# A change to a kernel

A Trainium2 kernel in raw Bass. Each change is traced through the code before it is run; then its result is given, and at the end why.

## The inputs

The reference program's inputs, by name, type and shape:

~~~text
x: float32 [2, 1024, 2048]
ctx_4096: float32 [2, 2048, 2048]
g_xattn: float32 [1]
g_ffn: float32 [1]
L0_xattn_x1_scale: float32 [1]
L0_xattn_x1_zp: float32 [1]
L0_xattn_x2_scale: float32 [1]
L0_xattn_x2_zp: float32 [1]
L0_ffn_U: float32 [2048, 512]
L0_ffn_S: float32 [512]
L0_ffn_V: float32 [2048, 512]
~~~

## The kernel

This version passes the check below. Parts that the changes do not touch are left out, as marked.

~~~python
import concourse.bass as bass
from concourse import mybir
from contextlib import ExitStack
def gated_block_program(nc, x, ctx_in, params, U_t, S, V, out):
    f32, bf16, f16 = mybir.dt.float32, mybir.dt.bfloat16, mybir.dt.float16
    i32, u8 = mybir.dt.int32, mybir.dt.uint8
    ALU, ACT, AX = mybir.AluOpType, mybir.ActivationFunctionType, mybir.AxisListType
    P = 128
    NB, SEQ, D = x.shape
    RANK = V.shape[1]
    KT = D // P
    RT = RANK // P
    W = 512
    HW = 1024
    NQ = D // W
    TB = SEQ // P
    NT = NB * TB
    CK = 2
    CQ = KT // CK
    CB = NQ * CQ
    KS = CQ - 1
    R = 4
    G = 3
# ... lines 24 to 37 left out
    es = ExitStack()
    with es:
        def sb(name, shape, dt):
# ... lines 41 to 62 stand in the diff
        st1 = sb("st1", [P, NQ, 6], f32)
        st2 = sb("st2", [P, R, NQ, 6], f32)
        ln1 = sb("ln1", [P, 2, 10], f32)
        ln2 = sb("ln2", [P, 2, 10], f32)
        r1p = sb("r1p", [P, R, NQ], f32)
        bvec = sb("bvec", [P, R, 2], f32)
        ssq = sb("ssq", [P, 8 + 2 * NQ], f32)
# ... lines 70 to 72 left out
        bank = [es.enter_context(nc.psum_tensor(f"bank{i}", [P, W], f32)) for i in range(8)]
        hs, hT = hbuf[:, 0, :, :], hbuf[:, 1, :, :]
        x_u8 = qn[:, HW:D].bitcast(u8)
        s_all = corr[:, 3 * W:3 * W + RANK]
        v_raw = u_hl[:, :, :, :, :].rearrange("p n r a w -> p (n r) (a w)").bitcast(f32)
        junk = hT.rearrange("p k w -> p (k w)").bitcast(bf16)
        flat2 = lambda a: a.rearrange("p a w -> p (a w)")
        v_room = v_hl[:, :, :, :].rearrange("p k a w -> p k (a w)").bitcast(f32)
# ... lines 81 to 91 stand in the diff
                   (flat2(stage[:, 0, :, :]), flat2(stage[:, 1, :, :])),
                   (flat2(u8r[:, 0:4, :]).bitcast(f32), flat2(u8r[:, 4:8, :]).bitcast(f32))]
        u_half = lambda n, i: u_homes[n][i]
        u_raw = lambda n, r: u_homes[n][r // 2][:, r % 2 * W:(r % 2 + 1) * W]
        (C_R1, C_R2, C_C1, C_C2, C_NC1, C_NC2, _, C_F2, C_TG1, C_TG2, C_AF1, C_AF2, C_A, C_AFF,
# ... lines 97 to 101 left out
        x_in = [[sem(f"x_in{i}_{n}") for n in range(NQ)] for i in range(R)]
# ... lines 103 to 105 left out
        spare_in = {k: sem(f"spare_in_{k}") for k in ("xn", "qn", "corr0", "corr1")}
        v_in = [sem(f"v_in{i}") for i in range(CQ)]
        u_in = [sem(f"u_in{n}") for n in range(NQ)]
        qT_in = sem("qT_in")
        xT_in = [sem(f"xT_in{g}") for g in range(2)]
        hT_in = sem("hT_in")
        hT_written = sem("hT_written")
# ... lines 113 to 119 stand in the diff
        tanh_ready = sem("tanh_ready")
        small = sem("small")
        ratio_ready = sem("ratio_ready")
# ... lines 123 to 126 left out
        ctx_u8_dve = sem("ctx_u8_dve")
        ctx_u8_pool = sem("ctx_u8_pool")
        q2_pool = sem("q2_pool")
# ... lines 130 to 135 stand in the diff
        root1_ready = sem("root1_ready")
        var2_ready = sem("var2_ready")
# ... lines 138 to 142 left out
        t_written = sem("t_written")
        t_read = sem("t_read")
        x1_row = sem("x1_row")
        x1_pre = sem("x1_pre")
        s1_done = sem("s1_done")
        x1_ready = sem("x1_ready")
        st2_ready = sem("st2_ready")
        xn_ready = sem("xn_ready")
        xs_hi = sem("xs_hi")
        xs_lo = sem("xs_lo")
        mm3_half = sem("mm3_half")
# ... lines 154 to 166 left out
        xq = lambda t, n: ring[:, t % R, n * W:(n + 1) * W]
        MIXED = [(6, 0), (6, 1), (7, 0), (6, 2), (6, 3), (7, 1), (7, 2), (7, 3)]
        unit = lambda t, n: G * n + t if t < G else 6 * NQ + MIXED.index((t, n)) if t in (6, 7) else NQ * t + n
# ... lines 170 to 172 left out
        on_dve = lambda c: c in WHOLE or CQ <= c < CB and c % 2 == 1
        act_u8 = lambda c: c + 1 - sum(i <= c for i in WHOLE + POOL_WHOLE)
        dve_count = lambda c: sum(on_dve(i) for i in range(c + 1))
        pool_count = lambda c: c + 1 - dve_count(c)
        unit_bank = lambda t, n: bank[4 * (n % 2) + t] if t < G else bank[(unit(t, n) - NQ * G) % 3]
        colsum_bank = lambda b, n: bank[4 * (n % 2) + 3] if b == 0 else bank[(0, 1, 3, 4)[n]]
        h_bank = lambda u: bank[3 + u % 2]
# ... lines 180 to 186 stand in the diff
        q2_chunk = lambda c: flat2(q2[:, c % CB // CQ, CK * (c % CQ):CK * (c % CQ) + CK, :])
        KORD = [[12, 13, 14, 15, 8, 9, 10, 11], [0, 1, 2, 3, 4, 5, 6, 7]]
        VORD = [k // 2 for g in KORD for k in g[::2]]
        VP = KT // 2
# ... lines 191 to 196 stand in the diff
        for c in range(CB):
            SPOT[c] = (stages[c % NST], stage_in[c % NST], c - NST)
        pair = lambda a: a.rearrange("p (a w) -> p a w", a=CK)
        PLACES = {"stage0": (stage0, stage_in[8]), "stage1": (stage1, stage_in[9]),
                  "xn": (pair(xn[:, :]), spare_in["xn"]), "qn": (pair(qn[:, :].bitcast(f32)), spare_in["qn"]),
                  "corr0": (pair(corr[:, 0:HW]), spare_in["corr0"]), "corr1": (pair(corr[:, HW:D]), spare_in["corr1"])}
# ... lines 203 to 216 left out
        def _(pool):
            def op2(c):
# ... lines 219 to 228 left out
                if b > 0:
                    pool.wait_ge(s1_done, unit(TB * b - 1, n) + 1)
                nc.gpsimd.tensor_scalar(q2_chunk(c), u8r[:, c % NU8, :], C_NC2, 1.0, ALU.add, ALU.mult)\
                    .then_inc(q2_pool, 1)
            def pre_row(t):
                pool.wait_ge(q_u8, part_count(t))
                pool.wait_ge(row_ready, t + 1)
                nc.gpsimd.tensor_scalar(xt(t), xt(t), bvec[:, t % R, 1:2], 1.0, ALU.add, ALU.mult).then_inc(x1_row, 1)
            def pre(t, n):
# ... lines 238 to 251 stand in the diff
            for n in range(NQ - 1):
                for i, c in enumerate(range(CQ * (n + 1), CQ * (n + 2), 2)):
                    op2(c)
                    if n == 0 and i < G:
                        pre_row(i)
                for t in range(G):
                    pre(t, n)
            for t in range(G):
                pre(t, NQ - 1)
            for t in range(G, NT):
# ... lines 262 to 273 stand in the diff
                        pre(t, n)
                elif t == 6:
# ... lines 276 to 280 left out
        def _(sp):
            def load_x(t, n):
                if t >= R:
                    sp.wait_ge(y_stored[t % R][n], 16 * (t // R))
                sp.dma_start(xq(t, n), x_rows[t * P:(t + 1) * P, n * W:(n + 1) * W]).then_inc(x_in[t % R][n], 16)
            def load_chunk(c):
                b, n, i = chunk(c)
                if c >= NST and c - NST in WHOLE:
                    sp.wait_ge(ctx_u8_dve, WHOLE.index(c - NST) + 1)
                elif c >= NST and c - NST in POOL_WHOLE:
                    sp.wait_ge(ctx_u8_pool, POOL_WHOLE.index(c - NST) + 1)
                elif c >= NST:
                    sp.wait_ge(ctx_u8, act_u8(c - NST))
                sp.dma_start(SPOT[c][0], ctx_k[b, :, CK * i:CK * i + CK, n * W:(n + 1) * W]).then_inc(SPOT[c][1], 16)
            def load_v(j):
# ... lines 296 to 302 stand in the diff
                sp.dma_start_transpose(qT_of(t), qn[:, :]).then_inc(qT_in, 16)
            def x_transpose_half(u, g):
                sp.wait_ge(xs_hi, 2 * u + g + 1)
                sp.wait_ge(xs_lo, 2 * u + g + 1)
                if u >= 1:
                    sp.wait_ge(mm3_half, 2 * (u - 1) + g + 1)
                else:
                    sp.wait_ge(s1_done, S1_END(G - 1))
                sp.dma_start_transpose(xT[:, g, :, :, :].rearrange("p a k w -> p (a k) w"),
                                       flat2(xs[:, g, :, :])).then_inc(xT_in[g], 16)
            def x_transpose(u):
                x_transpose_half(u, 0)
                x_transpose_half(u, 1)
            def h_transpose(u):
                sp.wait_ge(h_hi, u + 1)
# ... lines 318 to 325 stand in the diff
            def store(u, n):
                if NQ * u + n == NQ * NT - 1:
                    for h in range(2):
                        o = n * W + h * W // 2
                        sp.wait_ge(y_ready, NQ * NT + h)
                        sp.dma_start(out_rows[u * P:(u + 1) * P, o:o + W // 2], ring[:, u % R, o:o + W // 2])\
                            .then_inc(y_stored[u % R][n], 16)
                    return
                sp.wait_ge(y_ready, NQ * u + n + 1)
                sp.dma_start(out_rows[u * P:(u + 1) * P, n * W:(n + 1) * W], xq(u, n)).then_inc(y_stored[u % R][n], 16)
            def turn(u, h=True, x=None, x_last=None):
# ... lines 337 to 422 left out
            for n in range(NQ):
                store(4, n)
            for n in range(NQ):
                load_x(8, n)
            h_transpose(6)
            turn(5, False)
            q_transpose(8)
            h_transpose(7)
# ... lines 431 to 448 stand in the diff
        @block.tensor
        def _(pe):
            def q_pieces(t, h):
# ... lines 452 to 461 stand in the diff
                    pe.wait_ge(q2_dve, dve_count(c))
                else:
                    pe.wait_ge(q2_pool, pool_count(c))
            def colsum(n, k0=0, k1=KT):
                if k0 == 0 and n >= 2:
                    pe.wait_ge(corr_ready, n - 1)
# ... lines 468 to 479 stand in the diff
                else:
                    pe.wait_ge(h_hi, TB - 1 + n - 2)
                    pe.wait_ge(h_lo, TB - 1 + n - 2)
                for a in range(CK):
                    mm = nc.tensor.matmul(colsum_bank(1, n)[:, :], ones_h[:, :], k_sums(n)[:, a * W:(a + 1) * W],
                                          start=(a == 0), stop=(a == CK - 1))
                mm.then_inc(colsum_done, 1)
            def s1_part(t, n, k0=0, k1=KT):
                i = unit(t, n)
                if k0 == 0:
                    if t < G:
                        if n == 0:
                            pe.wait_ge(t_read, 2 * t + 1)
                        if n >= 2:
                            pe.wait_ge(x1_ready, unit(t, n - 2) + 1)
                    else:
                        if n == 0:
                            pe.wait_ge(qT_in, 16 * (t - G + 1))
                        if i < NQ * G + 3:
                            pe.wait_ge(x1_ready, unit(i - NQ * G, 2) + 1)
                        else:
                            pe.wait_ge(x1_ready, i - 2)
                        if t == TB and n == 0:
                            pe.wait_ge(corr_ready, 2 * NQ - 1)
                for k in range(k0, k1):
                    if t < G and n == 0 and k == KT // 2:
                        pe.wait_ge(t_read, 2 * t + 2)
                    mm = nc.tensor.matmul(unit_bank(t, n)[:, :], qT_of(t)[:, k, :], q2[:, n, k, :],
                                          start=(k == 0), stop=(k == KT - 1))
                if k1 == KT:
                    mm.then_inc(s1_done, 1)
# ... lines 511 to 516 stand in the diff
                elif u == 1:
                    pe.wait_ge(x1_ready, unit(0, NQ - 1) + 1)
                    pe.wait_ge(norm_ready, 1)
# ... lines 520 to 526 left out
                for g in range(2):
# ... lines 528 to 537 left out
                    for a, k in enumerate(KORD[g]):
                        if u == 0 and a % 2 == 0:
                            pe.wait_ge(split_lo, VORD.index(k // 2) + 1)
                        mm = nc.tensor.matmul(h_bank(u)[:, :], xT[:, g, 0, k % 8, :], v_hl[:, k, 1, :],
                                              start=False, stop=(g == 1 and a == 7))
                    mm.then_inc(mm3_half, 1)
            def x_pieces(g):
                pe.wait_ge(xs_hi, 2 * X_PE + g + 1)
                pe.wait_ge(xs_lo, 2 * X_PE + g + 1)
                for half in range(2):
                    if 2 * g + half < 3:
                        pe.wait_ge(x1_ready, S1_END(TB - 1) - (2, 1, 0)[2 * g + half])
                    else:
# ... lines 551 to 566 stand in the diff
                    pe.wait_ge(hT_copied, H_PE.index(u) + 1)
                else:
                    pe.wait_ge(hT_in, 16 * h_dma(u))
                for n in range(NQ):
                    i = NQ * u + n
                    if i < 2:
                        pe.wait_ge(x1_ready, unit(1 + i, NQ - 1) + 1)
# ... lines 574 to 578 left out
                    if u == 0:
                        pe.wait_ge(split_hi, VP + RT * (n + 1))
                    t_hi, t_lo = hT_of(u)[:, 0:RT, :], hT_of(u)[:, RT:2 * RT, :]
                    if i == NQ * NT - 1:
                        for h in range(2):
# ... lines 584 to 586 left out
                            dst, w = y_bank(i + h)[:, o:o + W // 2], u_hl[:, n, :, :, o:o + W // 2]
# ... lines 588 to 590 left out
                            for r in range(RT):
                                mm = nc.tensor.matmul(dst, t_hi[:, r, :], w[:, r, 1, :], start=False, stop=(r == RT - 1))
# ... lines 593 to 597 left out
                    for r in range(RT):
                        if u == 0:
                            pe.wait_ge(split_lo, VP + RT * n + r + 1)
                        mm = nc.tensor.matmul(y_bank(i)[:, :], t_hi[:, r, :], u_hl[:, n, r, 1, :],
                                              start=False, stop=(r == RT - 1))
                    mm.then_inc(y_done, 1)
            def norm_sums(g):
                c0, c1 = 8 * g, 8 * g + 8
                pe.wait_ge(sq_done, c1)
                if g == 0:
                    pe.wait_ge(corr_ready, NQ - 1)
                    dst = bank[3][:, c0:c1]
                else:
                    pe.wait_ge(corr_ready, NQ)
                    dst = bank[7][:, c0:c1]
# ... lines 613 to 673 left out
            mm4(7)
            s1_part(8, 0)
            colsum_of_sums(3)
            for n in range(1, NQ):
# ... lines 678 to 689 stand in the diff
            def op1(c):
                act.wait_ge(SPOT[c][1], LANDED[c])
                if c >= NU8 and c < CB or c >= CB + NU8:
                    if on_dve(c - NU8):
                        act.wait_ge(q2_dve, dve_count(c - NU8))
                    else:
                        act.wait_ge(q2_pool, pool_count(c - NU8))
# ... lines 697 to 708 left out
            def op2(t):
                if t < G:
                    for h in range(2):
                        act.wait_ge(q_u8, part_count(t, h))
                        if h == 1:
                            act.wait_ge(qn_ready, part_count(t, 0))
                        nc.scalar.activation(qn[:, h * HW:(h + 1) * HW], x_u8[:, h * HW:(h + 1) * HW], ACT.Identity,
                                             bias=C_NC1, accum_out=r1p[:, t % R, h:h + 1]).then_inc(qn_ready, 1)
                else:
                    act.wait_ge(q_u8, part_count(t))
                    if t >= R:
                        act.wait_ge(row_ready, t - R + 1)
                    nc.scalar.activation(qn[:, :], x_u8, ACT.Identity, bias=C_NC1,
                                         accum_out=r1p[:, t % R, 0:1]).then_inc(qn_ready, 1)
# ... lines 723 to 729 stand in the diff
            def root2(u):
                act.wait_ge(var2_ready, u + 1)
                nc.scalar.activation(ln2[:, u % 2, 3:4], ln2[:, u % 2, 1:2], ACT.Sqrt, bias=C_EPS).then_inc(root2_ready, 1)
            def weight_root(g):
                w0, w1 = GROUPS[g]
                act.wait_ge(norm_total, g + 1)
                nc.scalar.activation(wsc[:, 1, w0:w1], wsc[:, 0, w0:w1], ACT.Sqrt).then_inc(norm_root, 1)
# ... lines 737 to 742 stand in the diff
                    act.wait_ge(xT_in[g], 16 * x_dma(u - 1))
                nc.scalar.activation(xs[:, g, 0, :], xhalf(u, g), ACT.Identity, bias=bias, scale=scale).then_inc(xs_hi, 1)
            def x_hi(u):
                x_hi_half(u, 0)
                x_hi_half(u, 1)
            def hid_hi(u):
                act.wait_ge(mm3_half, 2 * u + 2)
                if u - 1 in H_PE:
                    act.wait_ge(hT_written, H_PE.index(u - 1) + 1)
                elif u > 0:
                    act.wait_ge(hT_in, 16 * h_dma(u - 1))
                else:
                    act.wait_ge(s1_done, S1_END(G - 1))
                nc.scalar.activation(hs[:, 0:RT, :].rearrange("p k w -> p (k w)"), h_bank(u)[:, :], ACT.Copy, scale=HS)\
                    .then_inc(h_hi, 1)
# ... lines 758 to 921 left out
            hid_hi(7)
            stream(30, 32)
            root1(9)
            for n in range(NQ - 1):
                column_correction(1, n)
            op2(9)
# ... lines 928 to 946 stand in the diff
            smalls = [0]
            def step(ins):
# ... lines 949 to 976 left out
            def sums1(t):
                for n in range(NQ):
                    dve.wait_ge(x_in[t % R][n], 16 * (t // R + 1))
                    ins = nc.vector.bn_stats(st1[:, n, :], xq(t, n))
                ins.then_inc(st_done, 1)
            def variance1(t):
                mean, var, neg, _, half_var = [ln1[:, t % 2, i:i + 1] for i in range(5)]
                dve.wait_ge(st_done, t + 1)
                nc.vector.bn_aggr(ln1[:, t % 2, 0:2], st1[:, :, :]).then_inc(var1_ready, 1)
                dve.wait_ge(var1_ready, t + 1)
                early(ts(neg, mean, -1.0, None, ALU.mult))
                early(ts(half_var, var, EPS, -0.5, ALU.add, ALU.mult))
            def quantise(t):
# ... lines 990 to 995 left out
                step(ts(bias, neg, scale, P_Z1, ALU.mult, ALU.add))
                if 0 < t <= G:
                    dve.wait_ge(t_written, 2 * t)
                elif t > G:
                    dve.wait_ge(qT_in, 16 * (t - G))
                if t == R:
# ... lines 1002 to 1007 stand in the diff
                           ALU.mult, ALU.add).then_inc(q_u8, 1)
                else:
                    ts(x_u8, xt(t), scale, bias, ALU.mult, ALU.add).then_inc(q_u8, 1)
            def row_correction(t):
                dve.wait_ge(qn_ready, part_count(t))
                if t >= R:
                    dve.wait_ge(x1_row, t - R + 1)
                if t < G:
                    ins = ts(bvec[:, t % R, 1:2], r1p[:, t % R, 0:1], r1p[:, t % R, 1:2], C_AF2, ALU.add, ALU.mult)
                else:
                    ins = ts(bvec[:, t % R, 1:2], r1p[:, t % R, 0:1], C_AF2, None, ALU.mult)
                ins.then_inc(row_ready, 1)
            def op2(c):
                if c in WHOLE:
                    dve.wait_ge(SPOT[c][1], LANDED[c])
                    if c >= NU8:
                        dve.wait_ge(q2_dve, dve_count(c - NU8))
                    ts(u8r[:, c % NU8, :], flat2(SPOT[c][0]), C_R2, P_Z2, ALU.mult, ALU.add).then_inc(ctx_u8_dve, 1)
                    dve.wait_ge(ctx_u8_dve, WHOLE.index(c) + 1)
                else:
                    dve.wait_ge(ctx_u8, act_u8(c))
                ts(q2_chunk(c), u8r[:, c % NU8, :], C_NC2, None, ALU.add).then_inc(q2_dve, 1)
            def x1_unit(t, n):
                i = unit(t, n)
                dve.wait_ge(x1_pre, i + 1)
                dve.wait_ge(s1_done, i + 1)
                stt(xq(t, n), unit_bank(t, n)[:, :], C_A, xq(t, n), ALU.mult, ALU.add).then_inc(x1_ready, 1)
                dve.wait_ge(x1_ready, i + 1)
                nc.vector.bn_stats(st2[:, t % R, n, :], xq(t, n)).then_inc(st2_ready, 1)
# ... lines 1037 to 1045 stand in the diff
                dve.wait_ge(var2_ready, u + 1)
                early(ts(neg, mean, -1.0, None, ALU.mult))
                early(ts(half_var, var, EPS, -0.5, ALU.add, ALU.mult))
            def scale2(u):
# ... lines 1050 to 1055 left out
                ts(bias, neg, scale, None, ALU.mult).then_inc(ln2_ready, 1)
            def stats2(u):
                variance2(u)
                scale2(u)
            def x_lo_half(u, g):
                mean, scale = ln2[:, u % 2, 0:1], ln2[:, u % 2, 8:9]
                if 2 * u + g > 0:
                    dve.wait_ge(xs_lo, 2 * u + g)
                if u == TB and g == 0:
                    dve.wait_ge(colsum_done, 2 * NQ)
                if u == 6 and g == 0:
                    dve.wait_ge(ctx_u8, act_u8(XN_CHUNK))
                ts(xn[:, :], xhalf(u, g), mean, scale, ALU.subtract, ALU.mult).then_inc(xn_ready, 1)
                dve.wait_ge(xn_ready, 2 * u + g + 1)
                dve.wait_ge(xs_hi, 2 * u + g + 1)
                tt(xs[:, g, 1, :], xn[:, :], xs[:, g, 0, :], ALU.subtract).then_inc(xs_lo, 1)
            def x_lo(u):
                x_lo_half(u, 0)
                x_lo_half(u, 1)
# ... lines 1075 to 1080 left out
            def hid_lo(u):
                dve.wait_ge(h_hi, u + 1)
                flat = lambda a: a.rearrange("p k w -> p (k w)")
                stt(flat(hs[:, RT:2 * RT, :]), h_bank(u)[:, :], HS, flat(hs[:, 0:RT, :]), ALU.mult, ALU.subtract)\
                    .then_inc(h_lo, 1)
# ... lines 1086 to 1098 left out
            def y_unit(u, n):
                i = NQ * u + n
                if i == NQ * NT - 1:
                    for h in range(2):
                        o = h * W // 2
                        dve.wait_ge(y_done, i + 1 + h)
                        stt(xq(u, n)[:, o:o + W // 2], y_bank(i + h)[:, o:o + W // 2], cy[:, n:n + 1],
                            xq(u, n)[:, o:o + W // 2], ALU.mult, ALU.add).then_inc(y_ready, 1)
                    return
                dve.wait_ge(y_done, i + 1)
                stt(xq(u, n), y_bank(i)[:, :], cy[:, n:n + 1], xq(u, n), ALU.mult, ALU.add).then_inc(y_ready, 1)
            def y_units(u):
                for n in range(NQ):
                    y_unit(u, n)
# ... lines 1113 to 1301 left out
            y_unit(7, 2)
            row_correction(9)
            y_unit(7, 3)
            sums1(10)
            variance1(10)
# ... lines 1307 to 1340 stand in the diff
    import numpy as _np
    import concourse.bacc as _bacc
# ... lines 1343 to 1346 left out
    S = _np.asarray(inputs['L0_ffn_S'])
# ... lines 1348 to 1361 left out
~~~

## The check

Each version is built for the chip and then run in the instruction-level simulator with its race detector on. The run must end, and the outputs must be finite and agree with the reference within bounds. A version can fail by a data race, a semaphore race, a deadlock, NaN or inf, wrong values, a read of memory that it has not written, or a refusal by the build. The simulator fills memory that was never written with NaN and refuses most reads of bytes that still belong to an earlier tile. The race detector takes semaphore waits and drains, with what follows from them, as order. Queue order serves between TensorE's matmuls and transposes, except in the row-tile case below; on another engine it does not order a compute instruction's write after an earlier compute instruction's read, whatever the distance. It also counts as data races, when nothing orders them, two engines on one PSUM bank and 32-partition quadrant, reads included; two matmuls from different row tiles of one tiling mode into one bank and quadrant; and two Pool instructions in which different Q7 cores both read or both write the same 16 partitions, the cores being counted from each operand's start partition. A wait on an engine's compute instruction covers its earlier compute instructions. Most reads of SBUF or PSUM bytes last written under another tensor's name are refused, padding included.

## Change 1, to the kernel above

~~~diff
--- before.py
+++ after.py
@@ -41,22 +41,21 @@
             return es.enter_context(nc.sbuf_tensor(name, shape, dt))
         def sem(name):
             return es.enter_context(nc.semaphore(name))
-        q2 = sb("q2", [P, NQ, KT, W], bf16)
+        q2 = sb("q2", [P, NQ, KT, W], f16)
         v_hl = sb("v_hl", [P, KT, 2, W], f16)
         u_hl = sb("u_hl", [P, NQ, RT, 2, W], f16)
         ring = sb("ring", [P, R, D], f32)
         corr = sb("corr", [P, D], f32)
-        qn = sb("qn", [P, D], bf16)
-        qT = sb("qT", [P, 2, KT, P], bf16)
+        qn = sb("qn", [P, D], f16)
+        qT = sb("qT", [P, 2, KT, P], f16)
         xn = sb("xn", [P, HW], f32)
         xs = sb("xs", [P, 2, 2, HW], f16)
         xT = sb("xT", [P, 2, 2, KT // 2, P], f16)
         hbuf = sb("hbuf", [P, 2, 2 * RT, P], f16)
         stage = sb("stage", [P, 2, CK, W], f32)
         u8r = sb("u8r", [P, NU8, CK * W], u8)
-        ident_b = sb("ident_b", [P, P], bf16)
+        ident = sb("ident", [P, P], f16)
         ones_f = sb("ones_f", [P, P], f32)
-        ones_b = sb("ones_b", [P, P], bf16)
         ones_h = sb("ones_h", [P, P], f16)
         par = sb("par", [P, 6 + RT], f32)
         const = sb("const", [P, 24], f32)
@@ -81,11 +80,11 @@
         q2_room = q2[:, :, :, :].rearrange("p n k w -> p n (k w)").bitcast(f32)\
             .rearrange("p n (s a w) -> p n s a w", s=4, a=CK)
         stages = [v_room[:, CK * i:CK * i + CK, :] for i in range(8)] + [stage[:, i, :, :] for i in range(2)]
-        xT_q = lambda g: xT[:, g, :, :, :].rearrange("p a k w -> p (a k) w").bitcast(bf16)
+        xT_q = lambda g: xT[:, g, :, :, :].rearrange("p a k w -> p (a k) w")
         q_in = {0: qT[:, 1, :, :], 1: xT_q(0), 2: xT_q(1)}
         qT_of = lambda t: q_in[t] if t < G else qT[:, (t + 1) % 2, :, :]
-        h_home = {5: qT[:, 1, 0:2 * RT, :].bitcast(f16), 7: qT[:, 0, 0:2 * RT, :].bitcast(f16),
-                  NT - 1: qT[:, 1, 0:2 * RT, :].bitcast(f16)}
+        h_home = {5: qT[:, 1, 0:2 * RT, :], 7: qT[:, 0, 0:2 * RT, :],
+                  NT - 1: qT[:, 1, 0:2 * RT, :]}
         hT_of = lambda u: h_home.get(u, hT)
         u_homes = [(qn[:, :].bitcast(f32), flat2(qT[:, 1, :, :]).bitcast(f32)),
                    (flat2(v_raw[:, 3 * NQ:3 * NQ + 2, :]), flat2(v_raw[:, 3 * NQ + 2:KT, :])),
@@ -113,7 +112,6 @@
         hT_copied = sem("hT_copied")
         xT_written = sem("xT_written")
         xT_copied = sem("xT_copied")
-        ident_free = sem("ident_free")
         y_stored = [[sem(f"y_stored{i}_{n}") for n in range(NQ)] for i in range(R)]
         setup_ready = sem("setup_ready")
         ident_ready = sem("ident_ready")
@@ -130,6 +128,12 @@
         q2_dve = sem("q2_dve")
         colsum_done = sem("colsum_done")
         k_summed = sem("k_summed")
+        t_made = sem("t_made")
+        t1_made = sem("t1_made")
+        t4_made = sem("t4_made")
+        s_made = sem("s_made")
+        p_done = sem("p_done")
+        p_read = sem("p_read")
         corr_ready = sem("corr_ready")
         st_done = sem("st_done")
         var1_ready = sem("var1_ready")
@@ -180,7 +184,6 @@
         x_dma = lambda u: u + 1 - (u > X_PE)
         x_bank = lambda g, half: bank[(2 * g + half) % 3]
         h_dma = lambda u: u + 1 - sum(v <= u for v in H_PE)
-        ident_h = ident_b[:, :].bitcast(f16)
         y_bank = lambda i: bank[5 + i % 3]
         k_sums = lambda n: xn[:, 0:W].bitcast(f16) if n == 0 else xs[:, n // 3, (n - 1) % 2, :]
         chunk = lambda c: (c // CB, c % CB // CQ, c % CQ)
@@ -191,6 +194,24 @@
         GROUPS = ((0, 1), (1, NQ + 1))
         xhalf = lambda t, g: ring[:, t % R, (1 - g) * HW:(2 - g) * HW]
         S1_END = lambda t: unit(t, NQ - 1) + 1
+        PAIRS = [(t, t + 1) for t in range(TB + 2, NT, 2)]
+        KH = KT // 2
+        first_of = {a: p for p, (a, _) in enumerate(PAIRS)}
+        second_of = {b: p for p, (_, b) in enumerate(PAIRS)}
+        P1, P2, P6, P5, P7, P3, P4 = range(7)
+        NP = 7
+        pdone = lambda q, k: NP * q + k + 1
+        pbank = lambda q, k: bank[({P2: 2, P5: 1, P3: 1}.get(k, 0) - q) % 3]
+        a_part = lambda t, h: qT_of(t)[:, KH * h:KH * h + KH, :]
+        b_part = lambda n, h: q2[:, n, KH * h:KH * h + KH, :]
+        s_room = [xn[:, 0:W].bitcast(f16), qn[:, 0:HW], xn[:, W:HW].bitcast(f16), qn[:, HW:D]]
+        s_part = lambda i: s_room[i].rearrange("p (k w) -> p k w", k=KH)
+        t2_room = [stage[:, :, :, :].rearrange("p s a w -> p (s a w)").bitcast(f16),
+                   flat2(u8r[:, :, :]).bitcast(f16)]
+        t1_room = xT[:, :, :, :, :].rearrange("p g a k w -> p (g a k w)")
+        t4_room = xs[:, :, :, :].rearrange("p g a w -> p (g a w)")
+        t_part = lambda room: room.rearrange("p (k w) -> p k w", k=KH)
+        k_piece = lambda flat, c, size: flat[:, c * size:(c + 1) * size]
         stage0, stage1 = stages[8:10]
         room = [q2_room[:, 3, i, :, :] for i in range(4)]
         SPOT, used = {}, {}
@@ -238,14 +259,13 @@
                 pool.wait_ge(x1_row, t + 1)
                 pool.wait_ge(corr_ready, NQ * (t // TB) + n + 1)
                 nc.gpsimd.tensor_tensor(xq(t, n), xq(t, n), corr[:, n * W:(n + 1) * W], ALU.add).then_inc(x1_pre, 1)
-            nc.gpsimd.memset(ident_b[:, :], 0.0).then_inc(setup_ready, 1)
+            nc.gpsimd.memset(ident[:, :], 0.0).then_inc(setup_ready, 1)
             nc.gpsimd.memset(ones_f[:, :], 1.0).then_inc(setup_ready, 1)
-            nc.gpsimd.memset(ones_b[:, :], 1.0).then_inc(setup_ready, 1)
+            nc.gpsimd.memset(ones_h[:, :], 1.0).then_inc(setup_ready, 1)
             nc.gpsimd.memset(C_EPS, EPS).then_inc(setup_ready, 1)
             pool.wait_ge(setup_ready, 4)
-            nc.gpsimd.affine_select(out=ident_b[:, :], in_=ident_b[:, :], compare_op=ALU.not_equal, fill=1.0,
+            nc.gpsimd.affine_select(out=ident[:, :], in_=ident[:, :], compare_op=ALU.not_equal, fill=1.0,
                                     base=0, pattern=[[-1, P]], channel_multiplier=1).then_inc(ident_ready, 1)
-            nc.gpsimd.memset(ones_h[:, :], 1.0).then_inc(setup_ready, 1)
             for c in range(CQ):
                 if not on_dve(c):
                     op2(c)
@@ -262,12 +282,6 @@
                 if t == TB:
                     for c in range(CB, 2 * CB):
                         op2(c)
-                if t == G:
-                    pool.wait_ge(t_written, 2 * G)
-                    nc.gpsimd.memset(ident_h, 0.0).then_inc(ident_free, 1)
-                    pool.wait_ge(ident_free, 1)
-                    nc.gpsimd.affine_select(out=ident_h, in_=ident_h, compare_op=ALU.not_equal, fill=1.0, base=0,
-                                            pattern=[[-1, P]], channel_multiplier=1).then_inc(ident_ready, 1)
                 if t not in (6, 7):
                     pre_row(t)
                     for n in range(NQ):
@@ -296,7 +310,9 @@
                 sp.dma_start(v_raw[:, 2 * j:2 * j + 2, :], V_k[:, 2 * j:2 * j + 2, :]).then_inc(v_in[j], 16)
             def q_transpose(t):
                 sp.wait_ge(qn_ready, part_count(t))
-                if t > G:
+                if t >= PAIRS[1][0]:
+                    sp.wait_ge(p_done, 2 * NP * ((t - PAIRS[0][0]) // 2))
+                elif t > G:
                     sp.wait_ge(s1_done, S1_END(t - 2 if t > G + 1 else 0))
                 if t in (TB, TB + 1):
                     sp.wait_ge(y_done, NQ * (6 if t == TB else 8))
@@ -318,8 +334,10 @@
                 sp.wait_ge(h_lo, u + 1)
                 if u == 0:
                     sp.wait_ge(sq_done, 16)
-                if u in h_home:
-                    sp.wait_ge(s1_done, S1_END({7: 7, NT - 1: NT - 2}[u]))
+                if u == NT - 1:
+                    sp.wait_ge(p_done, 2 * NP * len(PAIRS))
+                elif u in h_home:
+                    sp.wait_ge(s1_done, S1_END(u))
                 elif u >= 1:
                     sp.wait_ge(y_done, NQ * {6: 5, 8: 7}.get(u, u))
                 sp.dma_start_transpose(hT_of(u), hs.rearrange("p k w -> p (k w)")).then_inc(hT_in, 16)
@@ -431,18 +449,52 @@
             turn(6, False)
             q_transpose(9)
             turn(7, False)
+            def stores(u):
+                for n in range(NQ):
+                    store(u, n)
+            def loads(t):
+                for n in range(NQ):
+                    load_x(t, n)
             q_transpose(10)
             x_transpose(8)
             x_transpose(9)
             h_transpose(8)
-            for u in range(TB, NT - 2):
-                if u + 3 < NT:
-                    q_transpose(u + 3)
-                x_transpose(u + 2)
-                turn(u)
-            h_transpose(NT - 1)
-            turn(NT - 2, False)
-            turn(NT - 1, False)
+            q_transpose(11)
+            for n in range(NQ):
+                store(8, n)
+                load_x(12, n)
+            h_transpose(9)
+            for a, b in PAIRS:
+                more = b + 2 < NT
+                x_transpose_half(a, 0)
+                x_transpose_half(a, 1)
+                store(a - 1, 0)
+                store(a - 1, 1)
+                if more:
+                    load_x(b + 2, 0)
+                store(a - 1, 2)
+                store(a - 1, 3)
+                if more:
+                    load_x(b + 2, 1)
+                x_transpose_half(b, 0)
+                if more:
+                    load_x(b + 2, 2)
+                    load_x(b + 2, 3)
+                x_transpose_half(b, 1)
+                if more:
+                    q_transpose(a + 2)
+                h_transpose(a)
+                if more:
+                    q_transpose(b + 2)
+                else:
+                    h_transpose(b)
+                for n in range(NQ):
+                    store(a, n)
+                    if a + 4 < NT:
+                        load_x(a + 4, n)
+                if more:
+                    h_transpose(b)
+            stores(NT - 1)
             for i in range(R):
                 for n in range(NQ):
                     sp.wait_ge(y_stored[i][n], 16 * (NT // R + (i == R - 1 and n == NQ - 1)))
@@ -452,10 +504,10 @@
                 if t == 2:
                     pe.wait_ge(t_read, h + 1)
                 pe.wait_ge(qn_ready, part_count(t, h))
-                dst = bank[4 + 2 * (t % 2) + h][:, :].bitcast(bf16)
+                dst = bank[4 + 2 * (t % 2) + h][:, :].bitcast(f16)
                 for k in range(8):
                     mm = nc.tensor.transpose(dst[:, k * P:(k + 1) * P], qn[:, (8 * h + k) * P:(8 * h + k + 1) * P],
-                                             ident_b[:, :])
+                                             ident[:, :])
                 mm.then_inc(t_written, 1)
             def need_chunk(c):
                 if on_dve(c):
@@ -468,12 +520,11 @@
                 for k in range(k0, k1):
                     if k % CK == 0:
                         need_chunk(CQ * n + k // CK)
-                    mm = nc.tensor.matmul(colsum_bank(0, n)[:, :], ones_b[:, :], q2[:, n, k, :],
+                    mm = nc.tensor.matmul(colsum_bank(0, n)[:, :], ones_h[:, :], q2[:, n, k, :],
                                           start=(k == 0), stop=(k == KT - 1))
                 if k1 == KT:
                     mm.then_inc(colsum_done, 1)
             def colsum_of_sums(n):
-                pe.wait_ge(setup_ready, 5)
                 pe.wait_ge(k_summed, KS * (n + 1))
                 if n < 2:
                     pe.wait_ge(xT_copied, 4)
@@ -511,6 +562,49 @@
             def s1(t):
                 for n in range(NQ):
                     s1_part(t, n)
+            def product(q, k):
+                p, j = divmod(q, 2)
+                a, b = PAIRS[p]
+                n0, n1 = 2 * j, 2 * j + 1
+                left, right = {P1: (a_part(a, 0), b_part(n0, 0)), P5: (s_part(0), t_part(t1_room)),
+                               P6: (s_part(1), t_part(t2_room[j])), P3: (s_part(2), b_part(n1, 1)),
+                               P7: (s_part(3), b_part(n1, 0)), P2: (a_part(a, 1), b_part(n0, 1)),
+                               P4: (a_part(b, 1), t_part(t4_room))}[k]
+                if k == P1:
+                    pe.wait_ge(qT_in, 16 * (b - G + 1))
+                    if q == 0:
+                        pe.wait_ge(x1_ready, S1_END(a - 1))
+                    else:
+                        pe.wait_ge(p_read, pdone(q - 1, P2))
+                elif k == P2:
+                    if q > 0:
+                        pe.wait_ge(p_read, pdone(q - 1, P3))
+                elif k == P6:
+                    pe.wait_ge(s_made, 4 * p + 2)
+                    pe.wait_ge(t_made, 4 * j + 4)
+                    pe.wait_ge(p_read, pdone(q, P1))
+                elif k == P5:
+                    if q > 0:
+                        pe.wait_ge(p_read, pdone(q - 1, P4))
+                elif k == P7:
+                    pe.wait_ge(s_made, 4 * p + 4)
+                    pe.wait_ge(p_read, pdone(q, P6))
+                elif k == P3:
+                    pe.wait_ge(p_read, pdone(q, P5))
+                else:
+                    pe.wait_ge(p_read, pdone(q, P7))
+                for i in range(KH):
+                    if i % 2 == 0 and k == P5:
+                        pe.wait_ge(t1_made, 4 * q + i // 2 + 1)
+                    elif i % 2 == 0 and k == P4:
+                        pe.wait_ge(t4_made, 4 * q + i // 2 + 1)
+                    mm = nc.tensor.matmul(pbank(q, k)[:, :], left[:, i, :], right[:, i, :],
+                                          start=(i == 0 and k in (P1, P2, P5)), stop=(i == KH - 1),
+                                          skip_group_check=k in (P6, P7, P4, P3))
+                mm.then_inc(p_done, 1)
+            def quad(q):
+                for k in range(NP):
+                    product(q, k)
             def mm3(u):
                 if u == 0:
                     pe.wait_ge(corr_ready, NQ - 1)
@@ -551,16 +645,16 @@
                         pe.wait_ge(xT_copied, 1)
                     dst = x_bank(g, half)[:, :].bitcast(f16)
                     for k in range(8):
-                        mm = nc.tensor.transpose(dst[:, k * P:(k + 1) * P], xs[:, g, half, k * P:(k + 1) * P], ident_h)
+                        mm = nc.tensor.transpose(dst[:, k * P:(k + 1) * P], xs[:, g, half, k * P:(k + 1) * P], ident[:, :])
                     mm.then_inc(xT_written, 1)
             def h_pieces(u):
                 if u == H_PE[0]:
-                    pe.wait_ge(ident_ready, 2)
+                    pe.wait_ge(ident_ready, 1)
                 pe.wait_ge(h_hi, u + 1)
                 pe.wait_ge(h_lo, u + 1)
                 dst = h_bank(u)[:, :].bitcast(f16)
                 for k in range(2 * RT):
-                    mm = nc.tensor.transpose(dst[:, k * P:(k + 1) * P], hs[:, k, :], ident_h)
+                    mm = nc.tensor.transpose(dst[:, k * P:(k + 1) * P], hs[:, k, :], ident[:, :])
                 mm.then_inc(hT_written, 1)
             def mm4(u):
                 if u in H_PE:
@@ -678,12 +772,15 @@
                 s1_part(8, n)
             s1(9)
             mm3(8)
-            s1(10)
-            for u in range(TB, NT - 1):
-                mm3(u + 1)
-                mm4(u)
-                if u + 3 < NT:
-                    s1(u + 3)
+            mm3(9)
+            mm4(8)
+            for p, (a, b) in enumerate(PAIRS):
+                quad(2 * p)
+                quad(2 * p + 1)
+                mm4(a - 1)
+                mm3(a)
+                mm3(b)
+                mm4(a)
             mm4(NT - 1)
         @block.scalar
         def _(act):
@@ -723,7 +820,7 @@
             def qT_half(t, h):
                 act.wait_ge(t_written, 2 * t + h + 1)
                 nc.scalar.activation(qT_of(t)[:, 8 * h:8 * h + 8, :].rearrange("p k w -> p (k w)"),
-                                     bank[4 + 2 * (t % 2) + h][:, :].bitcast(bf16), ACT.Copy).then_inc(t_read, 1)
+                                     bank[4 + 2 * (t % 2) + h][:, :].bitcast(f16), ACT.Copy).then_inc(t_read, 1)
             def root1(t):
                 act.wait_ge(var1_ready, t + 1)
                 nc.scalar.activation(ln1[:, t % 2, 3:4], ln1[:, t % 2, 1:2], ACT.Sqrt, bias=C_EPS).then_inc(root1_ready, 1)
@@ -737,6 +834,8 @@
             def x_hi_half(u, g):
                 scale, bias = ln2[:, u % 2, 8:9], ln2[:, u % 2, 9:10]
                 act.wait_ge(ln2_ready, u + 1)
+                if u in first_of and g == 0:
+                    act.wait_ge(p_done, 2 * NP * (first_of[u] + 1))
                 if u - 1 == X_PE:
                     act.wait_ge(xT_written, 2 * g + 2)
                 elif u > 0:
@@ -928,19 +1027,28 @@
             column_correction(1, 3)
             root1(10)
             op2(10)
+            root1(11)
             root2(8)
             x_hi(8)
             root2(9)
             x_hi(9)
             hid_hi(8)
-            for u in range(TB, NT - 1):
-                if u + 2 < NT:
-                    root2(u + 2)
-                    x_hi(u + 2)
-                if u + 3 < NT:
-                    root1(u + 3)
-                    op2(u + 3)
-                hid_hi(u + 1)
+            op2(11)
+            hid_hi(9)
+            for a, b in PAIRS:
+                more = b + 2 < NT
+                root2(a)
+                x_hi(a)
+                root2(b)
+                x_hi(b)
+                if more:
+                    root1(a + 2)
+                    op2(a + 2)
+                hid_hi(a)
+                if more:
+                    root1(b + 2)
+                    op2(b + 2)
+                hid_hi(b)
         @block.vector
         def _(dve):
             ts, stt, tt = nc.vector.tensor_scalar, nc.vector.scalar_tensor_tensor, nc.vector.tensor_tensor
@@ -1002,6 +1110,8 @@
                     dve.wait_ge(split_lo, VP + RT)
                 if t == TB:
                     dve.wait_ge(ctx_u8, act_u8(QN_CHUNK))
+                if t in first_of and first_of[t] > 0:
+                    dve.wait_ge(p_done, pdone(2 * first_of[t] - 1, P7))
                 if t < G:
                     for h in range(2):
                         ts(x_u8[:, h * HW:(h + 1) * HW], ring[:, t % R, h * HW:(h + 1) * HW], scale, bias,
@@ -1037,9 +1147,70 @@
             def x1_units(t, ns):
                 for n in ns:
                     x1_unit(t, n)
+            def t2_and_t3(j):
+                n0, n1 = 2 * j, 2 * j + 1
+                if j == 0:
+                    dve.wait_ge(q2_pool, pool_count(2 * CB - 1))
+                    dve.wait_ge(s1_done, S1_END(PAIRS[0][0] - 1))
+                for c in range(2):
+                    b12, b22 = [k_piece(flat2(b_part(n1, h)), c, 2 * HW) for h in range(2)]
+                    tt(b12, b22, b12, ALU.subtract).then_inc(t_made, 1)
+                for c in range(2):
+                    dve.wait_ge(t_made, 4 * j + c + 1)
+                    tt(k_piece(t2_room[j], c, 2 * HW), k_piece(flat2(b_part(n1, 0)), c, 2 * HW),
+                       k_piece(flat2(b_part(n0, 0)), c, 2 * HW), ALU.add).then_inc(t_made, 1)
+            def t1(q, c0, c1):
+                p, j = divmod(q, 2)
+                for c in range(c0, c1):
+                    if c == 0:
+                        dve.wait_ge(t_made, 4 * j + 4)
+                        if j == 0:
+                            dve.wait_ge(mm3_half, 2 * PAIRS[p][0])
+                        else:
+                            dve.wait_ge(p_done, pdone(q - 1, P5))
+                    tt(k_piece(t1_room, c, HW), k_piece(flat2(b_part(2 * j + 1, 1)), c, HW),
+                       k_piece(t2_room[j], c, HW), ALU.subtract).then_inc(t1_made, 1)
+            def t4(q, c0, c1):
+                p, j = divmod(q, 2)
+                for c in range(c0, c1):
+                    if c == 0:
+                        dve.wait_ge(t_made, 4 * j + 4)
+                        if j == 0:
+                            for g in range(2):
+                                dve.wait_ge(xT_in[g], 16 * x_dma(PAIRS[p][0] - 1))
+                        else:
+                            dve.wait_ge(p_done, pdone(q - 1, P4))
+                    tt(k_piece(t4_room, c, HW), k_piece(flat2(b_part(2 * j, 1)), c, HW),
+                       k_piece(t2_room[j], c, HW), ALU.subtract).then_inc(t4_made, 1)
+            def s_sums(p):
+                a, b = PAIRS[p]
+                A11, A12, A21, A22 = [flat2(a_part(t, h)) for t in (a, b) for h in range(2)]
+                S1, S2, S4, S3 = s_room
+                dve.wait_ge(qT_in, 16 * (b - G + 1))
+                dve.wait_ge(xs_lo, 2 * a)
+                tt(S1, A21, A22, ALU.add).then_inc(s_made, 1)
+                dve.wait_ge(s_made, 4 * p + 1)
+                tt(S2, S1, A11, ALU.subtract).then_inc(s_made, 1)
+                dve.wait_ge(s_made, 4 * p + 2)
+                tt(S4, A12, S2, ALU.subtract).then_inc(s_made, 1)
+                tt(S3, A11, A21, ALU.subtract).then_inc(s_made, 1)
+            def add_product(q, k):
+                p, j = divmod(q, 2)
+                a, b = PAIRS[p]
+                t, n = {P1: (a, 0), P5: (b, 1), P6: (a, 1), P3: (a, 1), P7: (b, 1), P2: (a, 0), P4: (b, 0)}[k]
+                n += 2 * j
+                if k in (P3, P7, P2):
+                    dve.wait_ge(p_read, pdone(q, {P3: P6, P7: P5, P2: P1}[k]))
+                else:
+                    dve.wait_ge(x1_pre, unit(t, n) + 1)
+                dve.wait_ge(p_done, pdone(q, k))
+                stt(xq(t, n), pbank(q, k)[:, :], C_A, xq(t, n), ALU.mult, ALU.add).then_inc(p_read, 1)
+                if k in (P3, P7, P2, P4):
+                    dve.wait_ge(p_read, pdone(q, k))
+                    nc.vector.bn_stats(st2[:, t % R, n, :], xq(t, n)).then_inc(st2_ready, 1)
             def variance2(u):
                 mean, var, neg, _, half_var = [ln2[:, u % 2, i:i + 1] for i in range(5)]
-                dve.wait_ge(st2_ready, S1_END(u))
+                dve.wait_ge(st2_ready, S1_END(u + 1) - 1 if u in first_of else S1_END(u))
                 if u >= 2:
                     dve.wait_ge(xs_hi, 2 * (u - 1))
                 nc.vector.bn_aggr(ln2[:, u % 2, 0:2], st2[:, u % R, :, :]).then_inc(var2_ready, 1)
@@ -1307,34 +1478,88 @@
             quantise(10)
             x1_unit(8, 0)
             row_correction(10)
-            x1_units(8, (1, 2, 3))
+            x1_unit(8, 1)
+            sums1(11)
+            x1_unit(8, 2)
+            variance1(11)
+            x1_unit(8, 3)
             stats2(8)
-            x_lo(8)
-            x1_units(9, range(NQ))
+            x_lo_half(8, 0)
+            x1_unit(9, 0)
+            x_lo_half(8, 1)
+            x1_units(9, (1, 2, 3))
             stats2(9)
             x_lo(9)
+            quantise(11)
             hid_lo(8)
-            x1_units(10, (0, 1))
-            sums1(11)
-            x1_unit(10, 2)
-            for u in range(TB, NT):
-                if u + 2 < NT:
-                    x1_unit(u + 2, 3)
-                    stats2(u + 2)
-                    if u + 3 < NT:
-                        variance1(u + 3)
-                        quantise(u + 3)
-                    x_lo(u + 2)
-                    if u + 3 < NT:
-                        row_correction(u + 3)
-                if u + 1 < NT:
-                    hid_lo(u + 1)
-                y_units(u)
-                if u + 3 < NT:
-                    x1_units(u + 3, (0, 1))
-                    if u + 4 < NT:
-                        sums1(u + 4)
-                    x1_unit(u + 3, 2)
+            t2_and_t3(0)
+            t2_and_t3(1)
+            t4(0, 0, 4)
+            hid_lo(9)
+            y_unit(8, 0)
+            t1(0, 0, 2)
+            y_unit(8, 1)
+            t1(0, 2, 4)
+            s_sums(0)
+            y_unit(8, 2)
+            row_correction(11)
+            y_unit(8, 3)
+            for p, (a, b) in enumerate(PAIRS):
+                q = 2 * p
+                more = b + 2 < NT
+                add_product(q, P1)
+                add_product(q, P2)
+                add_product(q, P6)
+                add_product(q, P5)
+                t1(q + 1, 0, 2)
+                add_product(q, P7)
+                t1(q + 1, 2, 4)
+                add_product(q, P3)
+                add_product(q, P4)
+                q += 1
+                add_product(q, P1)
+                t4(q, 0, 2)
+                add_product(q, P2)
+                t4(q, 2, 4)
+                add_product(q, P6)
+                add_product(q, P5)
+                add_product(q, P7)
+                add_product(q, P3)
+                stats2(a)
+                add_product(q, P4)
+                x_lo(a)
+                y_unit(a - 1, 0)
+                stats2(b)
+                y_unit(a - 1, 1)
+                y_unit(a - 1, 2)
+                x_lo_half(b, 0)
+                y_unit(a - 1, 3)
+                x_lo_half(b, 1)
+                if more:
+                    sums1(a + 2)
+                    variance1(a + 2)
+                    quantise(a + 2)
+                    row_correction(a + 2)
+                    sums1(b + 2)
+                    variance1(b + 2)
+                hid_lo(a)
+                if more:
+                    quantise(b + 2)
+                    t4(q + 1, 0, 4)
+                hid_lo(b)
+                if more:
+                    t1(q + 1, 0, 2)
+                y_unit(a, 0)
+                if more:
+                    t1(q + 1, 2, 4)
+                y_unit(a, 1)
+                if more:
+                    s_sums(p + 1)
+                y_unit(a, 2)
+                if more:
+                    row_correction(b + 2)
+                y_unit(a, 3)
+            y_units(NT - 1)
 _SCALARS = ['L0_xattn_x1_scale', 'L0_xattn_x2_scale', 'L0_xattn_x1_zp', 'L0_xattn_x2_zp', 'g_xattn', 'g_ffn']
 _OUTS = [((2, 1024, 2048), 'float32')]
 def kernel(**inputs):
~~~

### Trace

1. Hunks in order. Buffers: q2, qn, qT and the identity become f16, and ones_b goes. Views: xT_q and h_home lose their casts. Semaphores: ident_free goes; t_made, t1_made, t4_made, s_made, p_done, p_read arrive. Helpers: PAIRS, pbank, and rooms in xn, qn, stage, u8r, xT, xs. Pool: ones_h is memset early and the second identity build goes. SP: new waits in q_transpose and h_transpose, new tail order. PE: `product`, `quad`, new tail. ACT: p_done wait in x_hi_half, new tail. DVE: t2_and_t3, t1, t4, s_sums, add_product, new tail.

2. Sizes. x is 2 x 1024 x 2048, so KT=16, TB=8, NT=16, NQ=4, KH=8. The h bank of 512 columns gives RT=4. PAIRS = (10,11), (12,13), (14,15), q = 0..5. An S part needs 8·128 = 1024 f16: `xn[:, 0:W].bitcast(f16)` and `qn[:, 0:HW]` both give 1024. A T part needs 4096 f16, 8 KiB: stage holds 2·2·512 f32 = 8 KiB, and xT and xs hold 4096 f16 each. u8r is 8 KiB if NU8 = 8. Its value is left out; u_homes uses rows 0:8 and nothing printed uses more.

3. Algebra. T3 = B22−B12 in place, T2 = T3+B11, T1 = B22−T2 = B12−B11, T4' = B21−T2. S1 = A21+A22, S2 = S1−A11, S4 = A12−S2, S3 = A11−A21, and s_room order S1, S2, S4, S3 matches the unpacking. The base bank runs P1, +P6, +P7, +P4; the second runs P5, +P3; the third holds P2. add_product gives (a,0)=P1+P2; (a,1)=(P1+P6)+(P5+P3); (b,1)=P5+(P1+P6+P7); (b,0)=P1+P6+P7+P4'. With A22·T4' sign-flipped these are C11, C12, C22, C21. Correct.

4. Is f16 exact? Centred u8 values are integers if the centre is; its definition is left out. Even at magnitude 255, four terms make 1020, below f16's exact integer limit of 2048. PSUM accumulates in fp32.

5. Flags. P6 starts with start=False on P1's columns. The Trainium skill's PSUM page says bits stay set after the last matmul and that a synchronised mid-group read is allowed, so it adds. P1, P2, P5 start fresh; each has its own bank, so no start clears a live sum.

6. Banks. q=0: base 0, P5/P3 on 1, P2 on 2. q=1: base 2, P5/P3 on 0, P2 on 1. q1 P1 on bank 2 waits `p_read, pdone(q - 1, P2)`; q1 P2 on bank 1 waits P3's read; q1 P5 on bank 0 waits P4's read. Inside a quad, P6 waits P1's read, P7 P6's, P3 P5's, P4 P7's. DVE reads follow p_done in the same order. q=2 has base 1, again the previous P2 bank. q=0 waits x1_ready 40, which drains tile 9 from banks 0-2. y uses 5-7, h uses 3-4. No collision.

7. q2 modified in place: who still reads it? DVE waits s1_done S1_END(9)=40, after every plain S1 matmul. Column sums were consumed by PE before that. `q2_pool, pool_count(2 * CB - 1)` covers the last Pool reads of u8r and, through ctx_u8, ACT's reads of stage. DVE's own batch 0 chunks are waited for by PE's need_chunk, hence by s1_done.

8. xT as T1. t1(0) waits mm3_half 20, so mm3(9) is finished; t1(2) waits 24. j=1 waits P5 of the previous q. x_transpose(10) overwrites xT after xs_hi, and ACT's x_hi waits p_done 14, so both P5 reads are over. Pieces: 1024 columns are two k slices, matching `i // 2`. Counts 4q+1..4q+4 match four pieces per q.

9. xs as T4. t4(0) waits both xT_in for tile 9; those transposes waited on xs_hi and xs_lo. j=1 waits P4 of q−1. x_hi(10) waits p_done 14. Ordered.

10. xn and qn. s_sums waits `xs_lo, 2 * a`: 20, 24, 28, the whole of x_lo(a−1). It waits qT_in 16·9 = 144 for tiles 3..11. x_lo(a) rewrites xn after add_product(q,P4), by which all fourteen products are done. quantise(12) writes the S3 half of qn after p_done 12 = pdone(1,P7); P6 precedes it, so ACT's op2(12) may cover S2. S2 is read by S4 only after s_made 4p+2.

11. qT slots. q_transpose(12) and (13) wait p_done 14, (14) and (15) wait 28. DVE's reads of qT in s_sums are covered since P7 waits s_made 4p+4. h_transpose(15) into slot 1 waits 42. h_transpose(7) keeps S1_END(7).

12. DVE same-engine hazards in add_product: P2, P3, P7 each wait for the first stt into that unit (P1, P6, P5); bn_stats waits for its stt. P1, P6, P5, P4 wait x1_pre of their unit. st2_ready before stats2(10) is 40+4+3 = 47, equal to S1_END(11)−1; stats2(11) needs 48, given after P4.

13. Is there a deadlock before the loop? ACT's root1(11) needs variance1(11), placed before stats2(8). sums1(11) needs tile 11, loaded after store 7. h_transpose(8) needs hid_lo(8), after quantise(11), which needs q_transpose(10), earlier on SP. s_sums(0) needs q_transpose(11), placed before store(8,0). mm4(8) follows mm3(9); y_unit(8,0) follows hid_lo(9). It moves.

14. Loop, first trip. PE's mm4(9) needs h_transpose(9), issued before the loop. stats2(10) needs root2(10), which ACT issues before its p_done wait. SP's store(9,3) needs y_unit(9,3), which follows x_lo_half(11,0); that needs only xT_in of tile 10. x_transpose_half(11,0) needs mm3(10), whose y reads are ahead on DVE. sums1(13) needs load_x(13,3), issued before x_transpose_half(11,1). quantise(13) needs q_transpose(12), ahead of h_transpose(10). hid_hi(11) needs h_transpose(10). s_sums(1) needs q_transpose(13), before store(10,0). No cycle.

15. Middle and last trips. Trip 1 has b+2 = 15, so `more` holds, and it loads 15; a+4 = 16 stops the other load. Trip 2 does h_transpose(14) then (15), the latter in its own home, with mm3(15) before mm4(14). Stores cover 8..15 once, and final y_stored counts are unchanged.

16. Setup. Four memsets precede `setup_ready, 4`, and ones_h is among them; the wait for 5 is gone. ident_ready reaches 1, and h_pieces now asks for 1. Omitted lines might name ident_b or wait for 2; none printed does. The changed operands are f16 with f16 in transposes and matmuls, which suits the 2-byte DMA transpose too.

17. Weighing. No fault was followed to a failure. The riskiest new access is s_sums and quantise sharing qn with P6/P7, closed by `dve.wait_ge(p_done, pdone(2 * first_of[t] - 1, P7))`. The forecast is a pass; the remaining risk sits in unseen constants such as NU8.

Verdict before the run: it passes the check (chance of passing: 85 in 100).

### Result

The version passed the check. It also gave the right result on a Trainium2 chip.

## Why change 1 passed

A near version failed with a data race:

~~~text
RaceCondition: Single-core race (core 0)
READ(st2) without proper synchronization with prior op WRITE(st2) which is DVE instruction #564, but this READ is only synchronized with DVE instructions through #563.
Prior Instruction I-5933 : DVE BNStats wait:S[p_read]>=13 out=[dt.float32@st2_set+66:[[96, 128], [1, 6]]] in=[dt.float32@ring_set+5632:[[8192, 128], [1, 512]]]  update:S[st2_ready]++1
Current Instruction I-5936 : DVE BNStatsAggregate wait:S[xs_hi]>=18 out=[dt.float32@ln2_set:[[20, 128], [1, 2]]] in=[dt.float32@st2_set+48:[[96, 128], [1, 24]]]  update:S[var2_ready]++1
~~~

From that version to this one:

~~~diff
--- before.py
+++ after.py
@@ -1211,5 +1211,5 @@
             def variance2(u):
                 mean, var, neg, _, half_var = [ln2[:, u % 2, i:i + 1] for i in range(5)]
-                dve.wait_ge(st2_ready, S1_END(u) - (u in first_of))
+                dve.wait_ge(st2_ready, S1_END(u + 1) - 1 if u in first_of else S1_END(u))
                 if u >= 2:
                     dve.wait_ge(xs_hi, 2 * (u - 1))
~~~

The easiest place to break was `variance2(a)`, because the pair quads interleave the statistics of two tiles. `add_product` increments `st2_ready` in the order P2, P7, P3, P4, that is (a,0), (b,1), (a,1), (b,0), then the same with 2 added to n.

For a=10 the count starts at 40. The first quad takes it to 44, and (10,2), (11,3), (10,3) give 45, 46, 47. `stats2(a)` stands before the last P4, so the right wait is 47. `S1_END(u + 1) - 1` is 48-1 = 47, and tile 11 then waits for 48.

The near version waited for `S1_END(u) - (u in first_of)`, which is 43 and is met inside the first quad. The message shows the pair. The BNStats waits `p_read` 13 = pdone(1, P3) and writes st2+66 = 48+18, row 2, n=3, tile 10. The aggregate reads 24 values from st2+48.

The deciding rule is in the check's statement and the Vector engine skill page: the engine's queue and the DRAIN after every op do not make a same-engine read-after-write safe, so a wait or an explicit drain must cover the write. In the earlier kernel `S1_END(u)` was enough for these tail tiles, since `x1_unit` ran them one tile after another. The version passed in the simulator and gave the right result on the chip. The near version on a chip: not run.

The trace in hindsight. Step 12 decided it: it counted 40+4+3 = 47 before `stats2(10)` and 48 for tile 11, exactly the wait that the near version lacked. Step 17 named a different access, the shared `qn`, as riskiest.

One false step. Step 14 says `x_lo_half(11,0)` "needs only xT_in of tile 10". It also waits on `xs_lo` 22, `xn_ready` 23 and `xs_hi` 23, and the last needs `ln2_ready` 12. The absence of a cycle still holds.

Steps 2 (NU8), 4 (the centre's size), 13 (the load of tile 11) and 16 (other uses of the identity) leaned on left-out lines. The pass settles that these make no failure in the check.

To carry over. When a change interleaves the work of two tiles on one counting semaphore, list the increments in issue order and recompute each wait from the last write that its reader needs, same-engine readers on VectorE included.
